# A change to a kernel

A Trainium2 kernel in raw Bass. Each change is traced through the code before it is run; then its result is given, and at the end why.

## The inputs

The reference program's inputs, by name, type and shape:

~~~text
x: float32 [16, 512, 128]
adj: int32 [16, 512, 512]
L0_gnn_W: float32 [128, 128]
L0_gnn_a: float32 [1, 256]
L1_gnn_W: float32 [128, 128]
L1_gnn_a: float32 [256, 1]
L2_gnn_W_w: float32 [128, 128]
L2_gnn_W_b: float32 [128]
L2_gnn_ai_w: float32 [1, 128]
L2_gnn_ai_b: float32 [1]
L2_gnn_aj_w: float32 [1, 128]
L2_gnn_aj_b: float32 [1]
L3_gnn_adj: float32 [1]
L3_gnn_weight: float32 [4, 128, 128]
L3_gnn_bias: float32 [128]
~~~

## The kernel

This version passes the check below. Parts that the changes do not touch are left out, as marked.

~~~python
from contextlib import ExitStack
import concourse.bass as bass
from concourse import mybir
F32 = mybir.dt.float32
BF16 = mybir.dt.bfloat16
I32 = mybir.dt.int32
ALU = mybir.AluOpType
ACT = mybir.ActivationFunctionType
AX = mybir.AxisListType
P = 128
G = 16
N = 512
D = 128
C = N // P
REL = 4
EPS = 1e-5
SLOPE = 0.2
FLOOR = 1e-30
TINY = 1e-37
LAYERS = 3
S1, S2 = 129, 130
FIRST, ALL_STEPS = -4, 2 + G * (LAYERS + 1)
LAST_ATTENTION, ATTENTION_END = G * LAYERS - 4, G * LAYERS + 3
R_EIGHTY, EXPONENT, BIAS, Z, RZ = range(5)
class Item:
    def __init__(self, l, g, r):
        self.l, self.g, self.r, self.b, self.m = l, g, r % 4, r % 2, g % 8
        self.done = g + (G * l + 1)
        self.of_layer = g + 1
def item(n):
    return Item(n // G, n % G, n % G) if n >= 0 else None
def build(nc, x, adj, adj_rows, w_in, w_out, a_in, b2, ab2, w3, b3, out):
    ctx = ExitStack()
    with ctx:
        def sb(name, shape, dt=F32):
            return ctx.enter_context(nc.sbuf_tensor(name, shape, dt))
        def pb(name, shape, dt=F32):
            return ctx.enter_context(nc.psum_tensor(name, shape, dt))
        sems = {}
        def sem(name):
            if name not in sems:
                sems[name] = ctx.enter_context(nc.semaphore(name))
            return sems[name]
        X = sb("X", [P, G, C, D])
        MT = sb("MT", [P, G, C, N], BF16)
# ... lines 46 to 49 left out
        empty_col = sb("empty_col", [P, G, C])
        x_cur = sb("x_cur", [P, C, D])
        xT = sb("xT", [P, 2, N])
        x_sum = sb("x_sum", [P, 2])
        hx = sb("hx", [P, 4, C, 132])
        h_mean = sb("h_mean", [P, 8, D])
        h_scaled = sb("h_scaled", [P, 2, C, 132])
        smax_own = sb("smax_own", [P, 2])
        smax = sb("smax", [P, 2])
        shifts = sb("shifts", [P, 2, 3])
        factors_raw = sb("factors_raw", [P, 2, 3, C])
        factors = sb("factors", [P, 2, 3, C])
        q_rows = sb("q_rows", [P, N])
        edge = sb("edge", [P, C, N])
        PT = sb("PT", [P, 2, C, N])
        col_tmp = sb("col_tmp", [P, 2, 5, C])
        col_full = sb("col_full", [P, G, C])
        residual = sb("residual", [P, 2, C, D])
        lin = residual
        mean_term = sb("mean_term", [P, 2, C, D])
        z_row = sb("z_row", [P, 2, C])
        rz_row = sb("rz_row", [P, 2, C])
        y = sb("y", [P, 2, C, D])
        elu_exp = sb("elu_exp", [P, C, D])
        stats = sb("stats", [P, C, 6])
        mean_var = sb("mean_var", [P, 2, C, 2])
        var_eps = sb("var_eps", [P, 2, C])
        rstd = sb("rstd", [P, 2, C])
# ... lines 78 to 84 left out
        col_sum = sb("col_sum", [P, 2, C])
# ... lines 86 to 95 left out
        bias2_hi = sb("bias2_hi", [P, 130], BF16)
        bias2_mid = sb("bias2_mid", [P, 130], BF16)
        bias2_rest = sb("bias2_rest", [P, 130])
        bias2_parts = sb("bias2_parts", [P, 130], BF16)
        rank_one = sb("rank_one", [P, 2, P], BF16)
        bias2_col = sb("bias2_col", [P, 1])
        bias3 = sb("bias3", [P, D])
        ab2_sb = sb("ab2_sb", [P, 2])
        shift_k = sb("shift_k", [P, 5])
        b2_a = sb("b2_a", [P, 2])
        floor_col = sb("floor_col", [P, 1])
        minus_full = sb("minus_full", [P, G, C])
        flag_int = sb("flag_int", [P, 1], I32)
        xT_ps = pb("xT_ps", [P, N])
        h_ps = pb("h_ps", [P, 2, 512])
        rows_ps = pb("rows_ps", [P, N])
        o_ps = [pb(f"o_ps{b}", [P, C, 256]) for b in range(2)]
        h_all_ps = h_ps[:, :, 0:260].rearrange("p k (c w) -> p k c w", c=2)
        smax_ps, h_mean_ps = h_ps[:, 0, 260:260 + P], h_ps[:, 1, 260:260 + D]
        def h_chunk_ps(c, width):
            return h_ps[:, c // 2, (c % 2) * 130:(c % 2) * 130 + width]
        sums_ps = (xT_ps, rows_ps)
        block = ctx.enter_context(nc.Block())
        def halves_of(chunks):
            return chunks.rearrange("p (k c) w -> p k c w", k=2)
        def pipeline(slot, begin, end, items):
            for n in range(begin, end):
                slot(lambda k, n=n: item(n + k) if n + k < items else None, n)
        def last_layers(attention_slot, relation_slot):
            def slot(at, n):
                if n < ATTENTION_END:
                    attention_slot(lambda k: at(k) if at(k) and at(k).l < LAYERS else None, n)
                relation_slot(lambda k: at(k) if at(k) and at(k).l == LAYERS else None, n)
            return slot
        def halves(it):
            return it.of_layer + (G if it.l == 2 else 0)
        def settle(eng):
            eng.wait_ge(sem("ready"), 1)
        def not_binary(eng):
            eng.wait_ge(sem("flag"), 1)
            return eng.value_load(flag_int[0:1, 0:1], min_val=0, max_val=1) > 0
        @block.sync
        def _(sp):
            def load_x(it):
                sp.dma_start(X[:, it.g, :, :], x[it.g, :, :, :]).then_inc(sem(f"x_in{it.g}"), 16)
# ... lines 141 to 156 left out
        W_IN, B_IN = 16 * 3, 16 * 3
        @block.gpsimd
        def _(pool):
# ... lines 160 to 167 left out
            def load_mask(it):
                pool.dma_start(MT[:, it.g, :, :], adj[it.g, :, :, :]).then_inc(sem(f"mask_in{it.g}"), 16)
            def mean(it):
                if it.l == 2:
                    if it.g >= 2:
                        pool.wait_ge(sem("y_lin"), it.of_layer - 2)
                elif it.g >= 2:
                    pool.wait_ge(sem("residual"), it.done - 2)
                pool.wait_ge(sem("h_mean"), halves(it))
                if it.l == 0:
                    pool.wait_ge(sem("empty_row"), it.of_layer)
                pool.tensor_tensor(mean_term[:, it.b, :, :],
                                   h_mean[:, it.m, :].unsqueeze(1).broadcast_to([P, C, D]),
                                   empty_row[:, it.g, :].unsqueeze(2).broadcast_to([P, C, D]),
                                   ALU.mult).then_inc(sem("mean_raw"), 1)
            def add_residual(it):
                if it.g >= 2:
                    pool.wait_ge(sem("y_sum"), it.done - 2)
                pool.wait_ge(sem(f"x_in{it.g}"), 16)
                pool.wait_ge(sem("mean_raw"), it.done)
                pool.tensor_tensor(residual[:, it.b, :, :], X[:, it.g, :, :], mean_term[:, it.b, :, :],
                                   ALU.add).then_inc(sem("residual"), 1)
            def scale_h(it):
                if it.l == 1:
                    pool.wait_ge(sem("rz_col"), it.of_layer)
                    by, first = col_tmp[:, it.b, RZ, :], 1
                else:
                    pool.wait_ge(sem("factors"), halves(it))
                    by, first = factors[:, it.b, 2, :], 0
                if it.l > 0 or it.g >= 2:
                    pool.wait_ge(sem("att"), it.done - 2)
                pool.tensor_tensor(h_scaled[:, it.b, :, first:1 + D], hx[:, it.r, :, first:1 + D],
                                   by.unsqueeze(2).broadcast_to([P, C, 1 + D - first]),
                                   ALU.mult).then_inc(sem("h_scaled"), 1)
            def find_rstd(it):
                pool.wait_ge(sem("mean_var"), it.done)
                pool.tensor_tensor(var_eps[:, it.b, :], mean_var[:, it.b, :, 1], eps_tile[:], ALU.add)\
                    .then_inc(sem("var_eps"), 1)
                pool.wait_ge(sem("var_eps"), it.done)
                pool.tensor_tensor(rstd[:, it.b, :], var_eps[:, it.b, :], neg_half[:], ALU.pow)\
                    .then_inc(sem("rstd"), 1)
            def find_offset(it):
                pool.tensor_tensor(neg_mean[:, it.b, :], mean_var[:, it.b, :, 0], minus_one[:], ALU.mult)\
                    .then_inc(sem("neg_mean"), 1)
                pool.wait_ge(sem("rstd"), it.done)
                pool.wait_ge(sem("neg_mean"), it.done)
                pool.tensor_tensor(offset[:, it.b, :], neg_mean[:, it.b, :], rstd[:, it.b, :], ALU.mult)\
                    .then_inc(sem("offset"), 1)
            def elu_low(it):
                pool.wait_ge(sem("elu_exp"), it.done - G)
                pool.tensor_tensor(elu_exp[:, :, :], elu_exp[:, :, :], X[:, it.g, :, :], ALU.add)\
                    .then_inc(sem("elu_low"), 1)
            def attention_slot(at, n):
                if at(8) and at(8).l == 0:
                    load_mask(at(8))
                if at(1) and at(1).l != 1:
                    scale_h(at(1))
                if at(-1) and at(-1).l == 1:
                    elu_low(at(-1))
                if at(-1) and at(-1).l == 0:
                    mean(at(-1))
                    add_residual(at(-1))
                if at(1) and at(1).l == 2:
                    mean(at(1))
                if at(-1) and at(-1).l == 2:
                    elu_low(at(-1))
                if at(-2):
                    find_rstd(at(-2))
                    find_offset(at(-2))
                if at(1) and at(1).l == 1:
                    scale_h(at(1))
            def relation_slot(at, n):
                if at(1):
                    it = at(1)
                    pool.wait_ge(sem("y_sum"), it.done - 2)
                    pool.wait_ge(sem("x_new"), it.done - G)
                    pool.tensor_tensor(residual[:, it.b, :, :], X[:, it.g, :, :],
                                       bias3[:, :].unsqueeze(1).broadcast_to([P, C, D]),
                                       ALU.add).then_inc(sem("residual"), 1)
                if at(-1):
                    find_rstd(at(-1))
                    find_offset(at(-1))
            def redo():
                with pool.Fori(0, G) as g:
                    for l in range(LAYERS):
# ... lines 253 to 265 left out
                        else:
                            pool.wait_ge(sem("re_terms"), k)
                            pool.tensor_tensor(h_scaled[:, 0, :, 0:1 + D], hx[:, 0, :, 0:1 + D],
                                               factors[:, 0, 2, :].unsqueeze(2).broadcast_to([P, C, 1 + D]),
                                               ALU.mult).then_inc(sem("re_scaled"), 1)
                            pool.wait_ge(sem("re_empty"), k_outer)
                            pool.tensor_tensor(mean_term[:, 0, :, :],
                                               h_mean[:, 0, :].unsqueeze(1).broadcast_to([P, C, D]),
                                               empty_row[:, 0, :].unsqueeze(2).broadcast_to([P, C, D]),
                                               ALU.mult).then_inc(sem("re_mean"), 1)
                        if l > 0:
                            settle(pool)
# ... lines 278 to 284 left out
                    pool.tensor_tensor(residual[:, 0, :, :], X[:, g, :, :],
                                       bias3[:, :].unsqueeze(1).broadcast_to([P, C, D]),
                                       ALU.add).then_inc(sem("re_residual"), 1)
                    redo_offset(g * (LAYERS + 1) + (LAYERS + 1))
            def redo_offset(k):
# ... lines 290 to 310 left out
        def _(pe):
# ... lines 312 to 318 left out
            def transpose_x(rows):
                for c in range(C):
                    last = pe.transpose(xT_ps[:, c * P:(c + 1) * P], rows[:, c, :], ident[:])
                return last
            def next_transpose(it):
                if it.l > 0 or it.g >= 1:
                    pe.wait_ge(sem("xT"), it.done - 1)
                if it.l == 0:
                    pe.wait_ge(sem(f"x_in{it.g}"), 16)
                else:
                    pe.wait_ge(sem("x_new"), it.done - G)
                transpose_x(X[:, it.g, :, :]).then_inc(sem("xT_ps"), 1)
# ... lines 331 to 344 left out
            def project(it):
                pe.wait_ge(sem("xT"), it.done)
                if it.l > 0 or it.g >= 1:
                    pe.wait_ge(sem("hx"), it.done - 1)
                    pe.wait_ge(sem("smax"), it.done - 1)
                if it.l == 2 and it.g == 0:
                    pe.wait_ge(sem("bias2_parts"), 1)
                last = project_layer(it.l, it.b)
                last.then_inc(sem("h_ps"), 1)
            def spread_max(it):
                pe.wait_ge(sem("smax_own"), it.done)
                pe.transpose(smax_ps, smax_own[:, it.b:it.b + 1].broadcast_to([P, P]), ident[:])\
                    .then_inc(sem("smax_ps"), 1)
            def spread_rows(it):
                if it.l == 1:
                    pe.wait_ge(sem("hx"), it.done)
                else:
                    pe.wait_ge(sem("factors"), halves(it))
                last = item(it.done - 2)
                if last and last.l == 1:
                    pe.wait_ge(sem("edge_lin"), last.of_layer * C)
                elif last:
                    pe.wait_ge(sem("PT"), last.done * C)
                for c in range(C):
                    col = hx[:, it.r, c, S1:S1 + 1] if it.l == 1 else factors[:, it.b, 0, c:c + 1]
                    last = pe.transpose(rows_ps[:, c * P:(c + 1) * P], col.broadcast_to([P, P]), ident[:])
                last.then_inc(sem("rows_ps"), 1)
            def attend(it):
                pe.wait_ge(sem("PT"), it.done * C)
                pe.wait_ge(sem("h_scaled"), it.done)
                if it.done > 2 and item(it.done - 3).l == 0:
                    pe.wait_ge(sem("y_sum"), it.done - 2)
                first = 1 if it.l == 1 else 0
                for ic in range(C):
                    for jc in range(C):
                        last = pe.matmul(o_ps[it.b][:, ic, first:1 + D], PT[:, it.b, jc, ic * P:(ic + 1) * P],
                                         h_scaled[:, it.b, jc, first:1 + D], start=(jc == 0), stop=(jc == C - 1))
                last.then_inc(sem("att"), 1)
            def attention_slot(at, n):
                if at(1):
                    spread_rows(at(1))
                if at(2):
                    spread_max(at(2))
                if n == G + 2:
                    pe.wait_ge(sem("flag_own"), 1)
                    pe.wait_ge(sem("xT"), at(3).done)
                    pe.transpose(xT_ps[:, 0:P], flag_own[:, 0:1].broadcast_to([P, P]), ident[:])\
                        .then_inc(sem("flag_ps"), 1)
                    pe.wait_ge(sem("flag_max"), 1)
                if at(4):
                    next_transpose(at(4))
                if at(3):
                    project(at(3))
                if n == -1:
                    pe.wait_ge(sem("b_in"), B_IN)
                    pe.matmul(o_ps[1][:, 0, 0:2], bias2_col[:, 0:1].broadcast_to([P, P]), a_cols[:, 2, :],
                              start=True, stop=True).then_inc(sem("b2_ps"), 1)
                if at(0):
                    attend(at(0))
            def gather(it):
                pe.wait_ge(sem("split"), it.of_layer)
                if it.g == 0:
                    pe.wait_ge(sem("xT"), G * LAYERS)
                elif it.g == 1:
                    pe.wait_ge(sem("PT"), G * LAYERS * C)
                else:
                    pe.wait_ge(sem("sum_taken"), it.of_layer - 2)
                for jc in range(C):
                    for part in range(3):
# ... lines 414 to 416 left out
            def project_sum(it):
                pe.wait_ge(sem("sum_taken"), it.of_layer)
                if it.g < 2:
                    pe.wait_ge(sem("y_lin"), G - 1 + it.g)
                else:
                    pe.wait_ge(sem("y_sum"), it.done - 2)
                for c in range(C):
                    last = pe.matmul(o_ps[it.b][:, c, 1:1 + D], xT[:, it.b, c * P:(c + 1) * P], w_rel[:, 0, :],
                                     start=True, stop=True)
                last.then_inc(sem("att"), 1)
            def relation_slot(at, n):
                if at(1):
                    gather(at(1))
                if at(0):
                    project_sum(at(0))
# ... lines 432 to 481 left out
        def _(act):
# ... lines 483 to 493 left out
            def take_xT(it):
                act.wait_ge(sem("xT_ps"), it.done)
                if it.l > 0 or it.g >= 2:
                    act.wait_ge(sem("h_ps"), it.done - 2)
                extra = dict(accum_out=x_sum[:, it.b:it.b + 1]) if it.l in (0, 2) else {}
                act.activation(xT[:, it.b, :], xT_ps[:], ACT.Copy, **extra).then_inc(sem("xT"), 1)
            def take_h(it):
                act.wait_ge(sem("h_ps"), it.done)
                if it.l in (0, 2):
                    if it.l > 0 or it.g >= 8:
                        act.wait_ge(sem("mean_raw"), halves(it) - 8)
                    act.activation(h_mean[:, it.m, :], h_mean_ps, ACT.Copy,
                                   scale=1.0 / N).then_inc(sem("h_mean"), 1)
                act.copy(halves_of(hx[:, it.r, :, 1:131]), h_all_ps).then_inc(sem("hx"), 1)
            def node_factors(it):
                act.wait_ge(sem("smax"), it.done)
                act.activation(shifts[:, it.b, :], shift_k[:, 0:3], ACT.Copy, scale=smax[:, it.b:it.b + 1])\
                    .then_inc(sem("shifts"), 1)
                act.wait_ge(sem("shifts"), it.done)
                if it.l > 0 or it.g >= 2:
                    act.wait_ge(sem("PT"), (it.done - 2) * C)
                    act.wait_ge(sem("h_scaled"), it.done - 2)
                raw = factors_raw[:, it.b, :, :]
                act.activation(raw[:, 0, :], hx[:, it.r, :, S1], ACT.Relu, scale=1 - SLOPE,
                               bias=shifts[:, it.b, 0:1])
                act.activation(raw[:, 1, :], hx[:, it.r, :, S2], ACT.Exp, scale=1 - SLOPE,
                               bias=shifts[:, it.b, 1:2])
                act.activation(raw[:, 2, :], hx[:, it.r, :, S2], ACT.Exp, scale=SLOPE,
                               bias=shifts[:, it.b, 2:3]).then_inc(sem("factors_raw"), 1)
                act.wait_ge(sem("factors_raw"), halves(it))
                act.activation(factors[:, it.b, 0, :], raw[:, 0, :], ACT.Exp, scale=-1.0)
                act.activation(factors[:, it.b, 1:3, :], raw[:, 1:3, :], ACT.Identity, bias=floor_col[:, 0:1])\
                    .then_inc(sem("factors"), 1)
            def column_exponents(it):
                act.wait_ge(sem("smax"), it.done)
                act.activation(shifts[:, it.b, 0:2], shift_k[:, 3:5], ACT.Copy, scale=smax[:, it.b:it.b + 1])\
                    .then_inc(sem("shifts"), 1)
                act.wait_ge(sem("shifts"), it.done)
                act.activation(col_tmp[:, it.b, EXPONENT, :], hx[:, it.r, :, S2], ACT.Relu, scale=1 - SLOPE,
                               bias=shifts[:, it.b, 0:1]).then_inc(sem("exponent"), 1)
            def take_rows(it):
                act.wait_ge(sem("rows_ps"), it.done)
                if it.g >= 1:
                    act.wait_ge(sem("edge_lin"), (it.of_layer - 1) * C)
                act.activation(q_rows[:, :], rows_ps[:], ACT.Copy, scale=SLOPE).then_inc(sem("rows_taken"), 1)
            def edges(it, cs):
                if cs[0] == 0:
                    act.wait_ge(sem("col_bias"), it.of_layer)
                for c in cs:
                    act.wait_ge(sem("edge_lin"), it.g * C + (c + 1))
                    act.activation(edge[:, c, :], edge[:, c, :], ACT.Exp, bias=col_tmp[:, it.b, BIAS, c:c + 1],
                                   scale=col_full[:, it.g, c:c + 1]).then_inc(sem("edge"), 1)
            def elu(it):
                if it.l > 1 or it.g >= 1:
                    act.wait_ge(sem("elu_exp"), it.done - (G + 1))
                if it.l == 1:
                    act.wait_ge(sem("att"), it.done)
                    lin_ps = o_ps[it.b][:, :, 1:1 + D]
                    act.activation(elu_low_arg[:, :, :], lin_ps, ACT.Relu, scale=-1.0)\
                        .then_inc(sem("elu_low_arg"), 1)
                else:
                    act.wait_ge(sem("y_lin"), it.of_layer)
                    act.activation(elu_low_arg[:, :, :], lin[:, it.b, :, :], ACT.Relu, scale=-1.0)\
                        .then_inc(sem("elu_low_arg"), 1)
                if it.done > G + 1:
                    act.wait_ge(sem("y_sum"), it.done - 1)
                act.wait_ge(sem("elu_low_arg"), it.done - G)
                act.activation(elu_exp[:, :, :], elu_low_arg[:, :, :], ACT.Exp, scale=-1.0)\
                    .then_inc(sem("elu_exp"), 1)
            def normalize(b, g, offset_sem, done, name):
                act.wait_ge(offset_sem, done)
                for c in range(C):
                    last = act.activation(X[:, g, c, :], y[:, b, c, :], ACT.Identity, bias=offset[:, b, c:c + 1],
                                          scale=rstd[:, b, c:c + 1])
                last.then_inc(sem(name), 1)
            def take_norm(it):
                normalize(it.b, it.g, sem("offset"), it.done, "x_new")
            def flag(it):
                act.wait_ge(sem(f"mask_in{it.g}"), 16)
                if it.g >= 1:
                    act.wait_ge(sem("flag_sum"), it.of_layer - 1)
                act.activation(square_out[:, :], MT[:, it.g, :, :].rearrange("p c i -> p (c i)"), ACT.Square,
                               bias=minus_half[:, 0:1], accum_out=flag_sum[:, it.g, :])\
                    .then_inc(sem("flag_sum"), 1)
            def attention_slot(at, n):
                if at(1) and at(1).l == 1:
                    take_rows(at(1))
                if at(-1) and at(-1).l == 1:
                    elu(at(-1))
                if at(1) and at(1).l == 1:
                    edges(at(1), (0, 1))
                if at(2) and at(2).l in (0, 2):
                    node_factors(at(2))
                if at(2) and at(2).l == 1:
                    column_exponents(at(2))
                if at(-1) and at(-1).l == 2:
                    elu(at(-1))
                if at(1) and at(1).l == 1:
                    edges(at(1), (2, 3))
                if at(-3) and at(-3).l != 1:
                    take_norm(at(-3))
                if at(-2) and at(-2).l == 1:
                    take_norm(at(-2))
                if at(3):
                    take_h(at(3))
                if at(4):
                    take_xT(at(4))
                if n == -1:
                    act.wait_ge(sem("b2_ps"), 1)
                    act.copy(b2_a[:, :], o_ps[1][:, 0, 0:2]).then_inc(sem("b2_a"), 1)
                if at(0) and at(0).l == 0:
                    flag(at(0))
            def relation_slot(at, n):
                if at(3):
                    it = at(3)
                    act.wait_ge(sem("split_rest"), it.of_layer)
                    act.copy(split[:, it.r, 1, :, :], rest[:, it.b, :, :]).then_inc(sem("split_mid"), 1)
                if at(4):
                    it = at(4)
                    act.wait_ge(sem("x_new"), it.done - G)
                    if it.g >= 4:
                        act.wait_ge(sem("sums"), it.of_layer - 4)
                    act.copy(split[:, it.r, 0, :, :], X[:, it.g, :, :]).then_inc(sem("split_hi"), 1)
                if at(1):
                    it = at(1)
                    act.wait_ge(sem("sums"), it.of_layer)
                    if it.g >= 2:
                        act.wait_ge(sem("att"), it.done - 2)
# ... lines 622 to 627 left out
            def redo():
                with act.Fori(0, G) as g:
                    for l in range(LAYERS):
# ... lines 631 to 635 left out
                        if l != 1:
                            act.activation(h_mean[:, 0, :], h_mean_ps, ACT.Copy,
                                           scale=1.0 / N).then_inc(sem("re_h_mean"), 1)
                        act.copy(halves_of(hx[:, 0, :, 1:131]), h_all_ps).then_inc(sem("re_hx"), 1)
                        act.wait_ge(sem("re_smax"), k)
                        k0 = 3 if l == 1 else 0
                        act.activation(shifts[:, 0, 0:3 if l != 1 else 2], shift_k[:, k0:5 if l == 1 else 3], ACT.Copy,
                                       scale=smax[:, 0:1]).then_inc(sem("re_shifts"), 1)
                        act.wait_ge(sem("re_shifts"), k)
                        if l == 1:
                            act.activation(col_tmp[:, 0, EXPONENT, :], hx[:, 0, :, S2], ACT.Relu, scale=1 - SLOPE,
                                           bias=shifts[:, 0, 0:1]).then_inc(sem("re_terms"), 1)
                            act.wait_ge(sem("re_rows"), k)
                            act.activation(q_rows[:, :], rows_ps[:], ACT.Copy, scale=SLOPE)\
                                .then_inc(sem("re_rows_taken"), 1)
                            for c in range(C):
                                act.wait_ge(sem("re_edge_lin"), g * C + (c + 1))
                                act.activation(edge[:, c, :], edge[:, c, :], ACT.Exp, bias=col_tmp[:, 0, BIAS, c:c + 1],
                                               scale=col_full[:, 0, c:c + 1]).then_inc(sem("re_edge"), 1)
                        else:
                            raw = factors_raw[:, 0, :, :]
# ... lines 657 to 660 left out
                            act.activation(raw[:, 2, :], hx[:, 0, :, S2], ACT.Exp, scale=SLOPE,
                                           bias=shifts[:, 0, 2:3]).then_inc(sem("re_raw"), 1)
                            act.wait_ge(sem("re_raw"), g * 2 + (1 if l == 0 else 2))
                            act.activation(factors[:, 0, 0, :], raw[:, 0, :], ACT.Exp, scale=-1.0)
                            act.activation(factors[:, 0, 1:3, :], raw[:, 1:3, :], ACT.Identity, bias=floor_col[:, 0:1])\
                                .then_inc(sem("re_terms"), 1)
                        if l > 0:
# ... lines 668 to 670 left out
                            else:
                                act.wait_ge(sem("re_lin"), g * 2 + 2)
                                high = lin[:, 0, :, :]
                            act.activation(elu_low_arg[:, :, :], high, ACT.Relu, scale=-1.0).then_inc(sem("re_elu_arg"), 1)
                            act.wait_ge(sem("re_elu_arg"), g * 2 + l)
                            act.activation(elu_exp[:, :, :], elu_low_arg[:, :, :], ACT.Exp, scale=-1.0)\
# ... lines 677 to 688 left out
            def redo_norm(g, k):
                settle(act)
                act.wait_ge(sem("re_offset"), k)
                for c in range(C):
                    last = act.activation(X[:, g, c, :], y[:, 0, c, :], ACT.Identity, bias=offset[:, 0, c:c + 1],
                                          scale=rstd[:, 0, c:c + 1])
                last.then_inc(sem("re_x"), 1)
# ... lines 696 to 701 left out
        def _(dve):
# ... lines 703 to 708 left out
            for f, value in enumerate((1 - SLOPE, SLOPE - 1, -SLOPE, 1 - SLOPE, SLOPE)):
                dve.memset(shift_k[:, f:f + 1], value)
            dve.memset(hx[:, :, :, 0:1], 1.0).then_inc(sem("ones"), 1)
            def split_bias2():
                dve.wait_ge(sem("b2_a"), 1)
                dve.tensor_tensor(bias2[:, D:D + 2], b2_a[:, :], ab2_sb[:, :], ALU.add).then_inc(sem("bias2"), 1)
                dve.wait_ge(sem("bias2"), 1)
                dve.tensor_copy(bias2_hi[:, :], bias2[:, :]).then_inc(sem("bias2"), 1)
                dve.wait_ge(sem("bias2"), 2)
                dve.tensor_copy(bias2_parts[0:1, :], bias2_hi[0:1, :])
                dve.tensor_tensor(bias2_rest[:, :], bias2[:, :], bias2_hi[:, :], ALU.subtract)\
                    .then_inc(sem("bias2"), 1)
                dve.wait_ge(sem("bias2"), 3)
                dve.tensor_copy(bias2_mid[:, :], bias2_rest[:, :]).then_inc(sem("bias2"), 1)
                dve.wait_ge(sem("bias2"), 4)
                dve.tensor_copy(bias2_parts[32:33, :], bias2_mid[32:33, :])
                dve.tensor_tensor(bias2_parts[64:65, :], bias2_rest[64:65, :], bias2_mid[64:65, :], ALU.subtract)\
                    .then_inc(sem("bias2_parts"), 1)
            def own_max(it):
                dve.wait_ge(sem("hx"), it.done)
                if it.l == 1:
                    dve.tensor_scalar(col_tmp[:, it.b, R_EIGHTY, :], hx[:, it.r, :, S2], 1 - SLOPE, None,
                                      ALU.mult).then_inc(sem("r_eighty"), 1)
                s = S1 if it.l == 1 else S2
                dve.tensor_reduce(smax_own[:, it.b:it.b + 1], hx[:, it.r, :, s], AX.X, ALU.max)\
                    .then_inc(sem("smax_own"), 1)
            def take_max(it):
                dve.wait_ge(sem("smax_ps"), it.done)
                dve.tensor_reduce(smax[:, it.b:it.b + 1], smax_ps, AX.X, ALU.max).then_inc(sem("smax"), 1)
            def column_terms(it):
                t = col_tmp[:, it.b, :, :]
                dve.wait_ge(sem("exponent"), it.of_layer)
                dve.scalar_tensor_tensor(out=t[:, BIAS, :], in0=t[:, EXPONENT, :], scalar=shifts[:, it.b, 1:2],
                                         in1=minus_full[:, it.g, :], op0=ALU.add, op1=ALU.mult)\
                    .then_inc(sem("col_bias"), 1)
                dve.wait_ge(sem("rows_taken"), it.of_layer)
                for c in range(C):
                    dve.scalar_tensor_tensor(out=edge[:, c, :], in0=rows_ps[:], scalar=t[:, R_EIGHTY, c:c + 1],
                                             in1=q_rows[:, :], op0=ALU.add, op1=ALU.max)\
                        .then_inc(sem("edge_lin"), 1)
            def weights(it, cs):
                if cs[0] == 0:
                    if it.l > 0 or it.g >= 2:
                        dve.wait_ge(sem("att"), it.done - 2)
                    if it.l != 1:
                        dve.wait_ge(sem("rows_ps"), it.done)
                    if it.l == 0:
                        dve.wait_ge(sem(f"mask_in{it.g}"), 16)
                for c in cs:
                    m = MT[:, it.g, c, :]
                    if it.l == 1:
                        dve.wait_ge(sem("edge"), it.g * C + (c + 1))
                        dve.scalar_tensor_tensor(out=PT[:, it.b, c, :], in0=m, scalar=empty_col[:, it.g, c:c + 1],
                                                 in1=edge[:, c, :], op0=ALU.max, op1=ALU.mult,
                                                 accum_out=col_tmp[:, it.b, Z, c:c + 1]).then_inc(sem("PT"), 1)
                    else:
                        extra = dict(accum_out=col_sum[:, it.b, c:c + 1]) if it.l == 0 else {}
                        dve.scalar_tensor_tensor(out=PT[:, it.b, c, :], in0=rows_ps[:],
                                                 scalar=factors[:, it.b, 1, c:c + 1], in1=m, op0=ALU.max,
                                                 op1=ALU.mult, **extra).then_inc(sem("PT"), 1)
            def find_empty_columns(it):
                dve.wait_ge(sem("PT"), it.done * C)
                dve.tensor_scalar(empty_col[:, it.g, :], col_sum[:, it.b, :], 0.0, None, ALU.is_equal)\
                    .then_inc(sem("empty_col"), 1)
            def column_sums(it):
                dve.wait_ge(sem("PT"), it.done * C)
                z = col_tmp[:, it.b, Z, :]
                dve.tensor_scalar(z, z, TINY, None, ALU.max).then_inc(sem("z_col"), 1)
            def column_factors(it):
                dve.wait_ge(sem("z_col"), it.of_layer)
                dve.reciprocal(col_tmp[:, it.b, RZ, :], col_tmp[:, it.b, Z, :]).then_inc(sem("rz_col"), 1)
            def row_sums(it):
                dve.wait_ge(sem("att"), it.done)
                if it.l == 0:
                    dve.tensor_scalar(empty_row[:, it.g, :], o_ps[it.b][:, :, 0], 0.0, None, ALU.is_equal)\
                        .then_inc(sem("empty_row"), 1)
                dve.tensor_scalar(z_row[:, it.b, :], o_ps[it.b][:, :, 0], TINY, None, ALU.max)\
                    .then_inc(sem("z_row"), 1)
            def row_factors(it):
                dve.wait_ge(sem("z_row"), halves(it))
                dve.reciprocal(rz_row[:, it.b, :], z_row[:, it.b, :]).then_inc(sem("rz_row"), 1)
            def take_out(it):
                o = o_ps[it.b]
                if it.l not in (0, 2):
                    dve.wait_ge(sem("att"), it.done)
                if it.l == 2:
                    dve.wait_ge(sem("y_sum"), it.done - 2)
                elif it.l > 0 or it.g >= 2:
                    dve.wait_ge(sem("x_new"), it.done - 2)
                if it.l in (0, 2):
                    dve.wait_ge(sem("rz_row"), halves(it))
                    if it.l == 0:
                        dve.wait_ge(sem("residual"), it.done)
                    else:
                        dve.wait_ge(sem("mean_raw"), halves(it))
                    add, to = (residual, y) if it.l == 0 else (mean_term, lin)
                    for c in range(C):
                        last = dve.scalar_tensor_tensor(out=to[:, it.b, c, :], in0=o[:, c, 1:1 + D],
                                                        scalar=rz_row[:, it.b, c:c + 1], in1=add[:, it.b, c, :],
                                                        op0=ALU.mult, op1=ALU.add)
                    last.then_inc(sem("y_sum" if it.l == 0 else "y_lin"), 1)
                else:
                    dve.wait_ge(sem("residual"), it.of_layer + G)
                    dve.tensor_tensor(y[:, it.b, :, :], o[:, :, 1:1 + D], residual[:, it.b, :, :],
                                      ALU.add).then_inc(sem("y_sum"), 1)
            def add_elu(it):
                dve.wait_ge(sem("elu_low"), it.done - G)
                dve.wait_ge(sem("x_new"), it.done - 2)
                high = o_ps[it.b][:, :, 1:1 + D] if it.l == 1 else lin[:, it.b, :, :]
                dve.scalar_tensor_tensor(out=y[:, it.b, :, :], in0=high, scalar=0.0,
                                         in1=elu_exp[:, :, :], op0=ALU.max, op1=ALU.add).then_inc(sem("y_sum"), 1)
            def moments(b, y_sem, stats_sem, done):
                dve.wait_ge(y_sem, done)
                for c in range(C):
                    last = dve.bn_stats(stats[:, c, :], y[:, b, c, :])
                last.then_inc(stats_sem, 1)
            def mean_and_variance(b, stats_sem, done, name):
                settle(dve)
                dve.wait_ge(stats_sem, done)
                for c in range(C):
                    last = dve.bn_aggr(mean_var[:, b, c, :], stats[:, c, :])
                last.then_inc(sem(name), 1)
            def finish(it):
                if it.l > 0 or it.g >= 1:
                    dve.wait_ge(sem("mean_var"), it.done - 1)
                moments(it.b, sem("y_sum"), sem("stats"), it.done)
            def aggregate(it):
                mean_and_variance(it.b, sem("stats"), it.done, "mean_var")
            def attention_slot(at, n):
                if n == G - 1:
                    dve.wait_ge(sem("empty_col"), G)
                    dve.tensor_scalar(minus_full[:, :, :], empty_col[:, :, :], -1.0, None, ALU.add)
                    dve.tensor_scalar(col_full[:, :, :], empty_col[:, :, :], -1.0, 1.0, ALU.mult, ALU.add)\
                        .then_inc(sem("col_full"), 1)
                    dve.wait_ge(sem("col_full"), 1)
                if n == 0:
                    split_bias2()
                if at(-1) and at(-1).l in (0, 2):
                    row_sums(at(-1))
                if at(2):
                    take_max(at(2))
                if at(-1) and at(-1).l in (0, 2):
                    row_factors(at(-1))
                if at(1) and at(1).l == 1:
                    column_terms(at(1))
                if at(-2) and at(-2).l == 0:
                    take_out(at(-2))
                if at(-1) and at(-1).l == 2:
                    take_out(at(-1))
                if at(-2) and at(-2).l == 2:
                    add_elu(at(-2))
                if at(-2) and at(-2).l != 1:
                    finish(at(-2))
                if at(1):
                    weights(at(1), (0, 1))
                if at(-2) and at(-2).l != 1:
                    aggregate(at(-2))
                if at(-1) and at(-1).l == 1:
                    add_elu(at(-1))
                if at(-1) and at(-1).l == 1:
                    finish(at(-1))
                if at(1):
                    weights(at(1), (2, 3))
                if at(3):
                    own_max(at(3))
                if at(1) and at(1).l == 1:
                    column_sums(at(1))
                if at(-1) and at(-1).l == 1:
                    aggregate(at(-1))
                if at(1) and at(1).l == 0:
                    find_empty_columns(at(1))
                if at(1) and at(1).l == 1:
                    column_factors(at(1))
                if n == G + 1:
                    dve.wait_ge(sem("flag_sum"), G)
                    dve.tensor_reduce(flag_own[:, 0:1], flag_sum[:, :, 0], AX.X, ALU.max).then_inc(sem("flag_own"), 1)
                    dve.wait_ge(sem("flag_ps"), 1)
                    dve.tensor_reduce(flag_own[:, 1:2], xT_ps[:, 0:P], AX.X, ALU.max).then_inc(sem("flag_max"), 1)
                    dve.wait_ge(sem("flag_max"), 1)
                    dve.tensor_scalar(flag_int[:, :], flag_own[:, 1:2], 0.25 * C * N, None, ALU.is_gt)\
                        .then_inc(sem("flag"), 1)
            def relation_slot(at, n):
                if at(-1):
                    take_out(at(-1))
                    finish(at(-1))
                if at(3):
                    it = at(3)
                    dve.wait_ge(sem("split_mid"), it.of_layer)
                    dve.tensor_tensor(split[:, it.r, 2, :, :], rest[:, it.b, :, :], split[:, it.r, 1, :, :],
                                      ALU.subtract).then_inc(sem("split"), 1)
                if at(4):
                    it = at(4)
                    dve.wait_ge(sem("split_hi"), it.of_layer)
                    if it.g >= 2:
                        dve.wait_ge(sem("split"), it.of_layer - 2)
                    dve.tensor_tensor(rest[:, it.b, :, :], X[:, it.g, :, :], split[:, it.r, 0, :, :], ALU.subtract)\
                        .then_inc(sem("split_rest"), 1)
                if at(-1):
                    aggregate(at(-1))
            def redo():
                dve.sem_inc(sem("re_adj_free"), 1)
                with dve.Fori(0, G) as g:
                    dve.wait_ge(sem("re_in"), g * 32 + 32)
                    for l in range(LAYERS):
# ... lines 913 to 918 left out
                        if l == 1:
# ... lines 920 to 922 left out
                            dve.wait_ge(sem("re_mask"), g * 2 + 2)
                            dve.tensor_scalar(MT[:, g, :, :], positive, 1.0, None, ALU.mult).then_inc(sem("re_positive"), 1)
                            dve.tensor_reduce(col_sum[:, 0, :], positive, AX.X, ALU.add)\
                                .then_inc(sem("re_col_sum"), 1)
# ... lines 927 to 936 left out
                        if l == 1:
                            dve.tensor_scalar(col_tmp[:, 0, R_EIGHTY, :], hx[:, 0, :, S2], 1 - SLOPE, None,
                                              ALU.mult).then_inc(sem("re_r_eighty"), 1)
                        dve.tensor_reduce(smax_own[:, 0:1], hx[:, 0, :, S1 if l == 1 else S2], AX.X, ALU.max)\
                            .then_inc(sem("re_own"), 1)
                        dve.wait_ge(sem("re_max_ps"), k)
                        dve.tensor_reduce(smax[:, 0:1], smax_ps, AX.X, ALU.max).then_inc(sem("re_smax"), 1)
                        if l == 1:
                            redo_columns(g, k)
                        else:
                            dve.wait_ge(sem("re_rows"), k)
                            for c in range(C):
                                dve.scalar_tensor_tensor(out=PT[:, 0, c, :], in0=rows_ps[:],
                                                         scalar=factors[:, 0, 1, c:c + 1], in1=MT[:, g, c, :],
                                                         op0=ALU.max, op1=ALU.mult).then_inc(sem("re_PT"), 1)
                            dve.wait_ge(sem("re_att"), k)
                            dve.tensor_scalar(empty_row[:, 0, :], o_ps[0][:, :, 0], 0.0, None, ALU.is_equal)\
# ... lines 954 to 1018 left out
            def redo_moments(k):
                moments(0, sem("re_y"), sem("re_stats"), k)
                mean_and_variance(0, sem("re_stats"), k, "re_mean_var")
# ... lines 1022 to 1025 left out
def kernel(x, adj, L0_gnn_W, L0_gnn_a, L1_gnn_W, L1_gnn_a, L2_gnn_W_w, L2_gnn_W_b, L2_gnn_ai_w, L2_gnn_ai_b,
# ... lines 1027 to 1046 left out
    args = [nc.dram_tensor(name, a.shape, mybir.dt.from_np(a.dtype), kind="ExternalInput").ap()
            for name, a in arrays.items()]
    out = nc.dram_tensor("out", (G, P, C, D), F32, kind="ExternalOutput").ap()
# ... lines 1050 to 1053 left out
~~~

## The check

Each version is built for the chip and then run in the instruction-level simulator with its race detector on. The run must end, and the outputs must be finite and agree with the reference within bounds. A version can fail by a data race, a semaphore race, a deadlock, NaN or inf, wrong values, a read of memory that it has not written, or a refusal by the build. The simulator fills memory that was never written with NaN and refuses most reads of bytes that still belong to an earlier tile.

## Change 1, to the kernel above

~~~diff
--- before.py
+++ after.py
@@ -21,7 +21,8 @@
 S1, S2 = 129, 130
 FIRST, ALL_STEPS = -4, 2 + G * (LAYERS + 1)
 LAST_ATTENTION, ATTENTION_END = G * LAYERS - 4, G * LAYERS + 3
-R_EIGHTY, EXPONENT, BIAS, Z, RZ = range(5)
+R_EIGHTY, EXPONENT, BIAS, Z, RZ, ABOVE, BELOW, HINGE, WEIGHT = range(9)
+LOWEST, BIG = -430.0, 3e38
 class Item:
     def __init__(self, l, g, r):
         self.l, self.g, self.r, self.b, self.m = l, g, r % 4, r % 2, g % 8
@@ -62,7 +63,7 @@
         q_rows = sb("q_rows", [P, N])
         edge = sb("edge", [P, C, N])
         PT = sb("PT", [P, 2, C, N])
-        col_tmp = sb("col_tmp", [P, 2, 5, C])
+        col_tmp = sb("col_tmp", [P, 2, 9, C])
         col_full = sb("col_full", [P, G, C])
         residual = sb("residual", [P, 2, C, D])
         lin = residual
@@ -105,6 +106,7 @@
         b2_a = sb("b2_a", [P, 2])
         floor_col = sb("floor_col", [P, 1])
         minus_full = sb("minus_full", [P, G, C])
+        big_col = sb("big_col", [P, G, C])
         flag_int = sb("flag_int", [P, 1], I32)
         xT_ps = pb("xT_ps", [P, N])
         h_ps = pb("h_ps", [P, 2, 512])
@@ -357,7 +359,7 @@
                     .then_inc(sem("smax_ps"), 1)
             def spread_rows(it):
                 if it.l == 1:
-                    pe.wait_ge(sem("hx"), it.done)
+                    pe.wait_ge(sem("below"), it.of_layer)
                 else:
                     pe.wait_ge(sem("factors"), halves(it))
                 last = item(it.done - 2)
@@ -366,7 +368,7 @@
                 elif last:
                     pe.wait_ge(sem("PT"), last.done * C)
                 for c in range(C):
-                    col = hx[:, it.r, c, S1:S1 + 1] if it.l == 1 else factors[:, it.b, 0, c:c + 1]
+                    col = col_tmp[:, it.b, BELOW, c:c + 1] if it.l == 1 else factors[:, it.b, 0, c:c + 1]
                     last = pe.transpose(rows_ps[:, c * P:(c + 1) * P], col.broadcast_to([P, P]), ident[:])
                 last.then_inc(sem("rows_ps"), 1)
             def attend(it):
@@ -524,25 +526,16 @@
                 act.activation(factors[:, it.b, 0, :], raw[:, 0, :], ACT.Exp, scale=-1.0)
                 act.activation(factors[:, it.b, 1:3, :], raw[:, 1:3, :], ACT.Identity, bias=floor_col[:, 0:1])\
                     .then_inc(sem("factors"), 1)
-            def column_exponents(it):
-                act.wait_ge(sem("smax"), it.done)
-                act.activation(shifts[:, it.b, 0:2], shift_k[:, 3:5], ACT.Copy, scale=smax[:, it.b:it.b + 1])\
-                    .then_inc(sem("shifts"), 1)
-                act.wait_ge(sem("shifts"), it.done)
-                act.activation(col_tmp[:, it.b, EXPONENT, :], hx[:, it.r, :, S2], ACT.Relu, scale=1 - SLOPE,
-                               bias=shifts[:, it.b, 0:1]).then_inc(sem("exponent"), 1)
+            def column_hinge(it):
+                act.wait_ge(sem("above"), it.of_layer)
+                act.activation(col_tmp[:, it.b, HINGE, :], col_tmp[:, it.b, ABOVE, :], ACT.Exp, scale=SLOPE - 1)\
+                    .then_inc(sem("hinge"), 1)
             def take_rows(it):
                 act.wait_ge(sem("rows_ps"), it.done)
                 if it.g >= 1:
                     act.wait_ge(sem("edge_lin"), (it.of_layer - 1) * C)
-                act.activation(q_rows[:, :], rows_ps[:], ACT.Copy, scale=SLOPE).then_inc(sem("rows_taken"), 1)
-            def edges(it, cs):
-                if cs[0] == 0:
-                    act.wait_ge(sem("col_bias"), it.of_layer)
-                for c in cs:
-                    act.wait_ge(sem("edge_lin"), it.g * C + (c + 1))
-                    act.activation(edge[:, c, :], edge[:, c, :], ACT.Exp, bias=col_tmp[:, it.b, BIAS, c:c + 1],
-                                   scale=col_full[:, it.g, c:c + 1]).then_inc(sem("edge"), 1)
+                act.activation(q_rows[:, :], rows_ps[:], ACT.Exp, scale=SLOPE)
+                act.activation(rows_ps[:], rows_ps[:], ACT.Exp).then_inc(sem("rows_taken"), 1)
             def elu(it):
                 if it.l > 1 or it.g >= 1:
                     act.wait_ge(sem("elu_exp"), it.done - (G + 1))
@@ -580,16 +573,12 @@
                     take_rows(at(1))
                 if at(-1) and at(-1).l == 1:
                     elu(at(-1))
-                if at(1) and at(1).l == 1:
-                    edges(at(1), (0, 1))
                 if at(2) and at(2).l in (0, 2):
                     node_factors(at(2))
                 if at(2) and at(2).l == 1:
-                    column_exponents(at(2))
+                    column_hinge(at(2))
                 if at(-1) and at(-1).l == 2:
                     elu(at(-1))
-                if at(1) and at(1).l == 1:
-                    edges(at(1), (2, 3))
                 if at(-3) and at(-3).l != 1:
                     take_norm(at(-3))
                 if at(-2) and at(-2).l == 1:
@@ -726,26 +715,32 @@
                     .then_inc(sem("bias2_parts"), 1)
             def own_max(it):
                 dve.wait_ge(sem("hx"), it.done)
-                if it.l == 1:
-                    dve.tensor_scalar(col_tmp[:, it.b, R_EIGHTY, :], hx[:, it.r, :, S2], 1 - SLOPE, None,
-                                      ALU.mult).then_inc(sem("r_eighty"), 1)
                 s = S1 if it.l == 1 else S2
                 dve.tensor_reduce(smax_own[:, it.b:it.b + 1], hx[:, it.r, :, s], AX.X, ALU.max)\
                     .then_inc(sem("smax_own"), 1)
             def take_max(it):
                 dve.wait_ge(sem("smax_ps"), it.done)
                 dve.tensor_reduce(smax[:, it.b:it.b + 1], smax_ps, AX.X, ALU.max).then_inc(sem("smax"), 1)
-            def column_terms(it):
-                t = col_tmp[:, it.b, :, :]
-                dve.wait_ge(sem("exponent"), it.of_layer)
-                dve.scalar_tensor_tensor(out=t[:, BIAS, :], in0=t[:, EXPONENT, :], scalar=shifts[:, it.b, 1:2],
-                                         in1=minus_full[:, it.g, :], op0=ALU.add, op1=ALU.mult)\
-                    .then_inc(sem("col_bias"), 1)
+            def node_terms(it):
+                dve.wait_ge(sem("smax"), it.done)
+                if it.g >= 2:
+                    dve.wait_ge(sem("rows_ps"), it.done - 2)
+                dve.tensor_scalar(col_tmp[:, it.b, BELOW, :], hx[:, it.r, :, S1], smax[:, it.b:it.b + 1], LOWEST,
+                                  ALU.subtract, ALU.max).then_inc(sem("below"), 1)
+                dve.tensor_scalar(col_tmp[:, it.b, ABOVE, :], hx[:, it.r, :, S2], smax[:, it.b:it.b + 1], 0.0,
+                                  ALU.add, ALU.max).then_inc(sem("above"), 1)
+            def column_weight(it):
+                dve.wait_ge(sem("hinge"), it.of_layer)
+                dve.wait_ge(sem("big_col"), it.of_layer)
+                dve.tensor_tensor(col_tmp[:, it.b, WEIGHT, :], col_tmp[:, it.b, HINGE, :], big_col[:, it.g, :],
+                                  ALU.max).then_inc(sem("col_weight"), 1)
+            def edges(it):
                 dve.wait_ge(sem("rows_taken"), it.of_layer)
+                dve.wait_ge(sem("col_weight"), it.of_layer)
                 for c in range(C):
-                    dve.scalar_tensor_tensor(out=edge[:, c, :], in0=rows_ps[:], scalar=t[:, R_EIGHTY, c:c + 1],
-                                             in1=q_rows[:, :], op0=ALU.add, op1=ALU.max)\
-                        .then_inc(sem("edge_lin"), 1)
+                    dve.scalar_tensor_tensor(out=edge[:, c, :], in0=q_rows[:, :],
+                                             scalar=col_tmp[:, it.b, WEIGHT, c:c + 1], in1=rows_ps[:],
+                                             op0=ALU.mult, op1=ALU.max).then_inc(sem("edge_lin"), 1)
             def weights(it, cs):
                 if cs[0] == 0:
                     if it.l > 0 or it.g >= 2:
@@ -757,9 +752,9 @@
                 for c in cs:
                     m = MT[:, it.g, c, :]
                     if it.l == 1:
-                        dve.wait_ge(sem("edge"), it.g * C + (c + 1))
+                        dve.wait_ge(sem("edge_lin"), it.g * C + (c + 1))
                         dve.scalar_tensor_tensor(out=PT[:, it.b, c, :], in0=m, scalar=empty_col[:, it.g, c:c + 1],
-                                                 in1=edge[:, c, :], op0=ALU.max, op1=ALU.mult,
+                                                 in1=edge[:, c, :], op0=ALU.max, op1=ALU.min,
                                                  accum_out=col_tmp[:, it.b, Z, c:c + 1]).then_inc(sem("PT"), 1)
                     else:
                         extra = dict(accum_out=col_sum[:, it.b, c:c + 1]) if it.l == 0 else {}
@@ -770,6 +765,8 @@
                 dve.wait_ge(sem("PT"), it.done * C)
                 dve.tensor_scalar(empty_col[:, it.g, :], col_sum[:, it.b, :], 0.0, None, ALU.is_equal)\
                     .then_inc(sem("empty_col"), 1)
+                dve.tensor_scalar(big_col[:, it.g, :], col_sum[:, it.b, :], 0.0, BIG, ALU.is_equal, ALU.mult)\
+                    .then_inc(sem("big_col"), 1)
             def column_sums(it):
                 dve.wait_ge(sem("PT"), it.done * C)
                 z = col_tmp[:, it.b, Z, :]
@@ -835,12 +832,6 @@
             def aggregate(it):
                 mean_and_variance(it.b, sem("stats"), it.done, "mean_var")
             def attention_slot(at, n):
-                if n == G - 1:
-                    dve.wait_ge(sem("empty_col"), G)
-                    dve.tensor_scalar(minus_full[:, :, :], empty_col[:, :, :], -1.0, None, ALU.add)
-                    dve.tensor_scalar(col_full[:, :, :], empty_col[:, :, :], -1.0, 1.0, ALU.mult, ALU.add)\
-                        .then_inc(sem("col_full"), 1)
-                    dve.wait_ge(sem("col_full"), 1)
                 if n == 0:
                     split_bias2()
                 if at(-1) and at(-1).l in (0, 2):
@@ -850,7 +841,9 @@
                 if at(-1) and at(-1).l in (0, 2):
                     row_factors(at(-1))
                 if at(1) and at(1).l == 1:
-                    column_terms(at(1))
+                    edges(at(1))
+                if at(2) and at(2).l == 1:
+                    node_terms(at(2))
                 if at(-2) and at(-2).l == 0:
                     take_out(at(-2))
                 if at(-1) and at(-1).l == 2:
@@ -877,6 +870,8 @@
                     aggregate(at(-1))
                 if at(1) and at(1).l == 0:
                     find_empty_columns(at(1))
+                if at(2) and at(2).l == 1:
+                    column_weight(at(2))
                 if at(1) and at(1).l == 1:
                     column_factors(at(1))
                 if n == G + 1:
~~~

### Trace

1. Hunks in order.
- Constants: `col_tmp` columns grow from 5 to 9; `LOWEST` and `BIG` are new.
- Buffers: `col_tmp` gains 128 bytes per partition and `big_col` adds 256.
- `spread_rows`, layer 1: waits `below` and transposes `col_tmp[..BELOW..]` instead of `hx` column S1.
- ACT: `column_exponents` and `edges` go; `column_hinge` comes. `take_rows` now runs two Exp activations, and the second writes `rows_ps` in place.
- ACT slot: two `edges` calls go.
- DVE: `R_EIGHTY` goes from `own_max`; `node_terms`, `column_weight` and `edges` are new; layer-1 `weights` uses min and waits `edge_lin`.
- `find_empty_columns` also writes `big_col`; the `col_full`/`minus_full` block at n == 15 goes.

2. Arithmetic. With a = S1, r = S2 and M = smax, the terms are below = max(a−M, −430) and above = max(M+r, 0). The edge is max(exp(below), exp(0.2·below)·exp(−0.8·above)). For M+r > 0 this is exp(leaky(a+r) − (M+r)). For M+r < 0 it becomes exp(0.2(a−M)), which is also the softmax term. Both are at most 1, so min with a mask of 1 keeps them and a mask of 0 gives 0. In an empty column the weight is 3e38; the smallest q is exp(−86), about 4.5e-38, and the product is about 13, so min with 1 gives 1. The largest product is near 3e38, below fp32's maximum. The accumulation gave a sum with op1=mult, so it is not op1 itself; min does not change that reading.

3. Operands. `edges` on DVE reads `q_rows` in SBUF and `rows_ps` in PSUM: one PSUM tensor input, the limit that the Trainium skill's PSUM page gives. ACT writes `rows_ps` as fp32, the 4-byte dtype allowed there, and 512 values fill one bank. The tensor_scalar forms of `node_terms` mix one [P, 1] pointer with an immediate. These close.

4. Does `node_terms` read finished data? For item 16 (l=1, g=0), DVE slot n=14 runs `take_max`, then waits `smax` ≥ 17; `own_max` had waited `hx` 17 in slot 13. For g=2 the wait `rows_ps` ≥ 17 covers PE's read of BELOW from g=0, in the same b. ABOVE is free because `column_weight(g-2)` waited `hinge`, which follows ACT's read.

5. HINGE and WEIGHT. ACT's `column_hinge(g)` waits `above` ≥ g+1. DVE issues that increment in slot g+14, after `edges(g-2)` waited `col_weight` g−1 in slot g+13; the old HINGE read is therefore finished. WEIGHT is rewritten after `weights(g-2)` waited `edge_lin`, so its old readers have finished. For g=15 the same spacing holds.

6. `empty_col` loses the wait on G. `column_weight(g)` waits `big_col` ≥ g+1, and the `big_col` instruction follows the `empty_col` write in `find_empty_columns`, so the first layer-1 reader in `weights` comes after it. Both `col_sum` reads precede the next item's `PT` wait on DVE, and that next item still precedes reuse of the same b. Closed.

7. Can the slots deadlock? Item 16: `below` at DVE slot 14, `hinge` at ACT slot 14, `col_weight` at the end of DVE slot 14, PE `spread_rows` at slot 15, `take_rows` at ACT slot 15, then `edges` at DVE slot 15. In a middle slot, ACT's `elu(at(-1))` precedes `column_hinge`, and DVE's `add_elu` precedes `column_weight`, so the orders agree. At g=15 no `at(2)` of layer 1 remains, and `node_factors` for layer 2 resumes. There is no cycle.

8. `rows_ps` between engines. PE rewrites it for g+1 after `edge_lin` ≥ 4(g+1). DVE reads it after `rows_taken`, whose increment sits on the second activation. `q_rows` is protected by `edge_lin` of g−1. `edge` reuse is protected by `column_sums(g-1)` waiting `PT`. Cross-engine use closes.

9. `rows_ps` within ACT is another matter. The code is `act.activation(q_rows[:, :], rows_ps[:], ACT.Exp, scale=SLOPE)` and next `act.activation(rows_ps[:], rows_ps[:], ACT.Exp)`. The first reads all 512 columns; the second overwrites the same 512. There is no increment on the first and no wait between them. Does FIFO issue order close this? The Trainium skill's ScalarE page says back-to-back ACTIVATEs overlap by about 93 ns, so the second starts before the first completes. It states no ordering of one ACTIVATE's reads against the next one's writes.

10. How does the kernel treat such pairs elsewhere? `elu` waits `elu_exp` of the previous item before ACT rewrites `elu_low_arg`, which only ACT read. `flag` waits `flag_sum` before ACT rewrites the unused output `square_out`. `finish` waits `mean_var` before DVE rewrites `stats`; the relation slot waits `split` before DVE rewrites `rest`. `mean` waits `residual` before Pool rewrites `mean_term`. Each is a same-engine reuse closed by a semaphore. The in-place pair has no such line. Elementwise streaming might keep values right, since the second instruction trails the first by column, but a detector that asks for an ordering between accesses has none here.

11. Remaining places. `redo` and `redo_columns` are partly left out; their use of `minus_full` and `col_full` cannot be judged, though the printed redo still uses EXPONENT, BIAS and R_EIGHTY, which remain. `hx` reuse: ACT's `elu(g-4)` waits `att` before `take_h(g)`, so Pool's read is finished, and `column_weight(g-4)` follows `node_terms(g-4)`.

12. Weighing: arithmetic, cross-engine waits and slot order all close. The unclosed item is the read of `rows_ps` by the first Exp against its overwrite by the second, first met at item 16. It is present on every schedule; what remains uncertain is whether in-order streaming on ACT counts as an order. The forecast is a data race on `rows_ps`.

Verdict before the run: it fails with a data race (chance of passing: 42 in 100).

### Result

The version deadlocked.

~~~text
DeadlockException: Deadlock detected!
simulate(): machine quiescent with 7 timeline(s) still parked — deadlock:
  Core 0: ACT waits for an instruction of its own.
  The program has branches, so an instruction said to be still to come may never run.
  Core 0: ACT is stuck at I-4771 (EventSemaphore, just before kernel.py:519): shifts (Sem212) is 17 and must be >= 33. ACT I-4797 (Activation, kernel.py:512) would add 1, but comes 19 instructions after this wait, on the same engine; 14 more instructions would add to it.
  Core 0: PE is stuck at I-2533 (EventSemaphore, just before kernel.py:372): factors (Sem142) is 16 and must be >= 17. ACT I-4777 (Activation, kernel.py:527) would add 1, but comes 5 instructions after I-4771, where ACT is stuck; 15 more instructions would add to it.
  Core 0: DVE is stuck at I-6973 (TensorReduce, kernel.py:719): hx (Sem184) is 33 and must be >= 34. ACT I-4786 (TensorCopy, kernel.py:509) would add 1, but comes 12 instructions after I-4771, where ACT is stuck; 14 more instructions would add to it.
  Core 0: SP is stuck at I-8184 (EventSemaphore): barrier_Pool_Activation_PE_DVE_SP_release (Sem97) is 0 and must be >= 1. PL I-8187 (EventSemaphore) would add 4, but comes 349 instructions after I-636, where PL is stuck.
  Core 0: PL is stuck at I-636 (EventSemaphore, just before kernel.py:201): rz_col (Sem157) is 15 and must be >= 16. DVE I-6983 (Reciprocal, kernel.py:776) would add 1, but comes 7 instructions after I-6973, where DVE is stuck.
~~~

## Trying a fix

ACT is stuck in `node_factors` of item 32 (l=2, g=0), slot 30: `shifts` is 17 and must be >= 33. Layer 0 gave 16 increments and this item's own Copy the 17th. The wait `act.wait_ge(sem("shifts"), it.done)` also counts 16 of layer 1, which came from `column_exponents`; the change removes that function but keeps the count. The 15 increments still named would reach only 32, and all lie behind the wait. PE (`factors` 17), DVE (`hx` 34 in `own_max`) and Pool (`rz_col` 16) are stalled behind ACT. Step 7 let `node_factors` resume without counting. The repair must count layers 0 and 2 only, which `halves(it)` does, as in the `factors_raw` wait. No other printed wait keeps a count that lost its increments; `edge_lin` and `PT` still get C per item.

~~~diff
--- before.py
+++ after.py
@@ -512,5 +512,5 @@
                 act.activation(shifts[:, it.b, :], shift_k[:, 0:3], ACT.Copy, scale=smax[:, it.b:it.b + 1])\
                     .then_inc(sem("shifts"), 1)
-                act.wait_ge(sem("shifts"), it.done)
+                act.wait_ge(sem("shifts"), halves(it))
                 if it.l > 0 or it.g >= 2:
                     act.wait_ge(sem("PT"), (it.done - 2) * C)
~~~

`halves(it)` asks for 1 to 16 in layer 0 and 17 to 32 in layer 2, exactly each item's own increment, so the read of `shifts` stays ordered and ACT goes on. No space is added. The in-place Exp on `rows_ps` ran for all layer-1 items before the stall with no race named, though a later report is possible. Values, above all the sum taken with `ALU.min`, are still unchecked. A pass is more likely than not. Chance of passing: 76 in 100.

The patched version passed the check.

The run confirms that layer 2 now ends and that no race, deadlock or bad value is reported, with the outputs, which rest on the sum under `ALU.min`, inside the bounds; the patched version was not run on a chip. The patch cures the fault: ACT still waits for the item's own write of `shifts`, with no order added and nothing of the change given up. No other printed wait is on `shifts`.

## Why change 1 failed

A wait needs increments that can come before it; the rule comes from the code and the message. Before the change, the 16 increments of `column_exponents` kept the count in step with `done`. A chip would hang too, because every increment of `shifts` still to come lies behind the wait on ACT's own stream; the Trainium skill's page on debugging hangs lists unsatisfiable semaphore waits as a cause.

The trace in hindsight. Step 7 went wrong: "At g=15 no `at(2)` of layer 1 remains, and `node_factors` for layer 2 resumes. There is no cycle." It assumed that layer 2's counts still held. Step 1 had recorded that `column_exponents` goes, but its `.then_inc(sem("shifts"), 1)` was not set against the wait on `shifts` that survives in `node_factors`.

Step 12 repeated that error in "slot order all close", and made the in-place `rows_ps` pair, which steps 9 and 10 had left open, the forecast fault. The patched version keeps that pair unchanged and its run reported no race, so the checker does not object. The 93 ns overlap that step 9 cites does not show that a later write overtakes an earlier read, so for the chip the question stays open.

To carry over. When a change deletes a block that increments a semaphore, list every remaining wait on that name and recount its target at the first item after the gap, especially where the target is a running count over all layers.
